# A change to a kernel

A Trainium2 kernel in raw Bass. Each change is traced through the code before it is run; then its result is given, and at the end why.

## The inputs

From the reference program:

~~~python
kernel_name = 'mk_recurrent_d1_jaxref_r8_23be85'
~~~

The reference program's inputs, by name, type and shape:

~~~text
L0_attn_hidden_states: float32 [2, 1024, 512]
L0_attn_w_qkv: float32 [1536, 512]
L0_attn_q_ln_w: float32 [512]
L0_attn_q_ln_b: float32 [512]
L0_attn_k_ln_w: float32 [512]
L0_attn_k_ln_b: float32 [512]
L0_attn_w_out: float32 [512, 512]
L0_ffn_lora_A: float32 [8, 16, 512]
L0_ffn_lora_B: float32 [8, 512, 16]
L0_ffn_W: float32 [512, 512]
L0_ffn_bias: float32 [512]
L0_ffn_lora_weights: float32 [8]
~~~

## The kernel

This version passes the check below. Parts that the changes do not touch are left out, as marked.

~~~python
from contextlib import ExitStack
import concourse.bass as bass
from concourse import mybir
F32 = mybir.dt.float32
F32R = mybir.dt.float32r
BF16 = mybir.dt.bfloat16
ALU = mybir.AluOpType
ACT = mybir.ActivationFunctionType
AX = mybir.AxisListType
P = 128
B, S, D = 2, 1024, 512
H = 32
HD = D // H
DC = D // P
TILES = B * S // P
GT = 4
GROUPS = TILES // GT
SB = S // P
CLIP = 8.0
LN_EPS = 1e-5
NR, LR = 8, 16
LORA_SCALE = 32 / LR
QH = 4
QUADS = B * H // QH
BUFS = 3
PARTS = 3
N_ALIBI = 4 * PARTS
HALF = 64
TERMS = [(0, 0), (0, 1), (1, 0)]
R_DOT = N_ALIBI
R_MAX = R_DOT + len(TERMS) * HD
K_MAX = R_MAX
R_LOW = R_MAX + 2
K_EXP = R_LOW + 1
CW = 512
MASKED = -1e30
TB = 4
assert K_EXP <= HALF
UNITS = [(1, kb) for kb in (0, 7, 1, 6, 2, 5, 3, 4)] + [(0, kb) for kb in (0, 3, 1, 2)]
NU, NU1 = 12, 8
NPROB = 4
LAG = 2
def unit_cols(u):
    c, kb = UNITS[u]
    q0 = max(CW * c, P * kb)
    return q0, CW * (c + 1) - q0
def is_diag(u):
    c, kb = UNITS[u]
    return kb >= 4 * c
def unit_pairs(u):
    return 2 if unit_cols(u)[1] > CW // 2 else 1
DIAG1 = sum(is_diag(u) for u in range(NU1))
DIAG = sum(is_diag(u) for u in range(NU))
def diag_before(u):
    return sum(is_diag(x) for x in range(u))
MAX = [[(0, 0, 0), (0, 4, 1), (1, 0, 0), (1, 4, 1)], [(0, 1, 0), (1, 1, 0)],
       [(0, 2, 0)], [(1, 2, 0)], [(0, 3, 0)], [(1, 3, 0)],
       [(0, 4, 0)], [(1, 4, 0)], [(0, 5, 0)], [(1, 5, 0)], [(0, 5, 1), (1, 5, 1)], [(0, 6, 0)], [(1, 6, 0)],
       [(0, 6, 1)], [(1, 6, 1)], [(0, 7, 0)], [(1, 7, 0)], [(0, 7, 1)], [(1, 7, 1)]]
NMAX, END0, END1 = len(MAX), 5, len(MAX) - 1
def piece_cols(qb, kc):
    return min(CW, P * (qb + 1) - CW * kc)
HEAD = 9
TURN_R, NRED = 18, NMAX + 1
FIRST, LAST = QUADS, 0
def slot_at(r):
    i = HEAD + r - (r > TURN_R)
    return 1 + i // NMAX, i % NMAX
def slot_of_end(end):
    return next(r for r in range(NRED) if r != TURN_R and slot_at(r)[1] == end)
def has_slot(left, r):
    return r == TURN_R or slot_at(r)[0] <= left or left == LAST and r in WO_SLOTS
def has_unit(left, u):
    return left < FIRST if u < NU1 else left >= 1
def spread():
    out, done, cols = [], 0, [unit_cols(u)[1] for u in range(NU)]
    for u in range(NU):
        at = [sum(cols[:u]) + cols[u] * (j + 1) / 2 for j in range(2)]
        for a in at:
            upto = round(NRED * a / sum(cols))
            out.append(range(done, upto))
            done = upto
    return out
SPREAD = spread()
assert SPREAD[-1].stop == NRED
def after_slot(r):
    return min(NU - 1, next((u for u in range(1, NU) if SPREAD[2 * u - 1].stop > r), NU - 1))
ROWS_U = [after_slot(slot_of_end(end) + 2) for end in (END0, END1)]
ROWS_Q = [slot_at(slot_of_end(end))[0] for end in (END0, END1)]
assert ROWS_U[0] != ROWS_U[1]
HEAD_ROWS = int(HEAD > END0)
U_TAKE1 = NU1 - 1 + LAG
U_TAKE0 = LAG - 1
WO_SLOTS = (0, 1)
RING = 7
def places():
    exp_at, rows_at, red_at, owner, n_exp = {}, {}, {}, {}, 0
    at = 0
    for u in range(NU):
        for c in range(2):
            if ROWS_U[c] == u:
                rows_at[c], owner[at] = at, ("exp", n_exp)
                at, n_exp = at + 1, n_exp + 1
        for j in range(2):
            if j < unit_pairs(u):
                exp_at[u, j] = at
                for g in range(2):
                    owner[at] = ("exp", n_exp)
                    at, n_exp = at + 1, n_exp + 1
            for r in SPREAD[2 * u + j]:
                red_at[r] = at
                for g in range(2):
                    owner[at] = ("red", 2 * r + g)
                    at += 1
    return exp_at, rows_at, red_at, owner, n_exp
EXP_AT, ROWS_AT, RED_AT, OWNER, FULL_E = places()
PLACES = -(-len(OWNER) // RING) * RING
FULL_X = FULL_E - 2
def has_rows(left, c):
    return ROWS_Q[c] <= left
def has_place(left, at):
    if at not in OWNER:
        return False
    kind, number = OWNER[at]
    if kind == "red":
        return has_slot(left, number // 2)
    if at in ROWS_AT.values():
        return has_rows(left, 0 if ROWS_AT[0] == at else 1)
    return has_unit(left, max(u for (u, j), first in EXP_AT.items() if first <= at))
def count(left, kind, at=PLACES):
    return sum(OWNER[x][0] == kind for x in range(at) if has_place(left, x))
def exp_base(n, left):
    if left == FIRST:
        return HEAD_ROWS
    if left == LAST:
        return HEAD_ROWS + count(FIRST, "exp") + (QUADS - 2) * FULL_E + count(1, "exp") + FULL_E - count(2, "exp")
    return n * FULL_E + HEAD_ROWS + count(FIRST, "exp")
def red_base(n, left):
    if left == FIRST:
        return HEAD
    if left == LAST:
        return HEAD + (QUADS - 1) * NRED + count(1, "red") // 2
    return (n + 1) * NRED + HEAD
def unit_base(n, left):
    if left == FIRST:
        return 0
    return n * (FULL_X // 2) + sum(unit_pairs(u) for u in range(NU1, NU))
def pairs_before(left, u):
    return sum(unit_pairs(x) for x in range(u) if has_unit(left, x))
assert count(BUFS, "exp") == FULL_E == count(2, "exp") and count(2, "red") == 2 * NRED
assert all(has_place(FIRST, at) for at in range(PLACES - 2 * RING, PLACES) if at in OWNER)
def build(nc, x_in, w_qkv, q_w, q_b, k_w, k_b, w_out, lora_a, lora_b, ffn_w, ffn_bias, lora_w, alibi, out):
    with ExitStack() as ctx:
        sem = lambda name: ctx.enter_context(nc.semaphore(name))
        sb = lambda name, shape, dt: ctx.enter_context(nc.sbuf_tensor(name, shape, dt))
        scratch = {(t, part): nc.dram_tensor(f"{t}{part + 1}_scratch", [B, D, S], F32R, kind="Internal").ap()
                   for t in "qk" for part in range(2)}
        alibi_r = nc.dram_tensor("alibi_scratch", [2, H, N_ALIBI, S], F32R, kind="Internal").ap()
        psum = ctx.enter_context(nc.psum_tensor("psum", [P, 8, 512], F32))
        bank = [psum[:, i, :] for i in range(8)]
        v_all = sb("v_all", [P, QUADS, SB, QH * HD], F32)
        z_all = sb("z_all", [P, TILES, D], F32)
        ident = sb("ident", [P, P], F32)
        mask_q = [sb(f"mask_q{i}", [P, 2 * P], BF16) for i in range(2)]
        mask_k = [sb(f"mask_k{i}", [P, 2, 2 * P], BF16) for i in range(2)]
        qT0 = sb("qT0", [P, 2, S], F32R)
        kT0 = sb("kT0", [P, 2, S], F32R)
        ones = sb("ones", [2, P], F32)
        low = [sb(f"low_{t}", [1, S], F32) for t in "qk"]
        turner = Turner(nc, sem, sb, [bank[6], bank[7]], ident, scratch)
        quad_in = QuadLoads(sem, scratch, alibi, alibi_r, ones, low)
        project_stage(nc, sem, bank, turner, quad_in, v_all, z_all, ident, mask_q, mask_k, qT0, kT0, ones,
                      x_in, w_qkv, q_w, q_b, k_w, k_b, lora_a, lora_b, ffn_w, ffn_bias, lora_w)
        attn = v_all
        at = [turner.full[i][:, :, :].rearrange("p a t -> p (a t)") for i in range(2)]
        staged = sem("staged")
        av = attn[:, :, :, :].rearrange("p (b m) k f -> p b m k f", b=B)
        def stage(pool, n, i, t):
            pool.tensor_copy(at[t % 2].rearrange("p (m f) -> p m f", f=QH * HD),
                             av[:, bass.ds((i >> 1) % B, 1), :, bass.ds((i % 2) * TB + t, 1), :]
                             .rearrange("p a m k f -> p (a m k) f")).then_inc(staged, 1)
        qT = [qT0] + [sb(f"qT{i}", [P, 2, S], F32R) for i in range(1, BUFS)]
        kT = [kT0] + [sb(f"kT{i}", [P, 2, S], F32R) for i in range(1, BUFS)]
        assert (QUADS - 1) % BUFS == 0
        wo_hi = kT[1][:, :, :].rearrange("p a (b d) -> p (a b) d", d=D)
        wo_lo = qT[1][:, :, :].rearrange("p a (b d) -> p (a b) d", d=D)
        attend_stage(nc, sem, bank, turner, quad_in, qT, kT, v_all, ident, mask_q, mask_k, attn, w_out, wo_hi, wo_lo, stage)
        combine_stage(nc, sem, bank, x_in, wo_hi, wo_lo, z_all, at, staged, stage, ident, out)
class Turner:
    UP = 4
    FULL0, LO0, STORE0 = 4, 2, 32
    def __init__(self, nc, sem, sb, qk_bank, ident, scratch):
        self.nc, self.qk_bank, self.ident, self.scratch = nc, qk_bank, ident, scratch
        self.qk = [sb(f"qk{i}", [P, 2, 2, D], F32) for i in range(2)]
        self.full = [sb(f"full{i}", [P, 2, 2 * P], F32) for i in range(2)]
        self.part = [[sb(f"part{x + 1}_{i}", [P, 2, 2 * P], F32R) for i in range(2)] for x in range(2)]
        self.ln = sb("ln", [P, 4, DC], F32)
        self.qk_norm = sem("qk_norm")
        self.qk_turned = sem("qk_turned")
        self.qk_full = sem("qk_full")
        self.qk_hi = sem("qk_hi")
        self.qk_lo = sem("qk_lo")
        self.qk_store = [sem(f"qk_stored{i}") for i in range(2)]
    def tensor(self, pe, n, par, k, pair):
        pe.wait_ge(self.qk_norm, (n >> 2) * 2 + 2)
        pe.wait_ge(self.qk_full, 2 * n - 2 + self.FULL0)
        for x in range(2):
            c = 2 * (k % 2) + x
            for t in range(2):
                mm = pe.transpose(self.qk_bank[par][:, (2 * x + t) * P:(2 * x + t + 1) * P],
                                  self.qk[pair][:, k // 2, t, c * P:(c + 1) * P], self.ident[:, :])
        mm.then_inc(self.qk_turned, 1)
    def scalar(self, act, n, par, k, pair):
        i = k // 2
        act.wait_ge(self.qk_turned, n + 1)
        act.wait_ge(self.qk_lo, n - 1 + self.LO0)
        act.wait_ge(self.qk_store[par], (n >> 1) * 32 + self.STORE0)
        for x in range(2):
            c = 2 * (k % 2) + x
            act.activation(self.full[par][:, x, :], self.qk_bank[par][:, x * 2 * P:(x + 1) * 2 * P], ACT.Identity,
                           bias=self.ln[:, 2 * i + 1, c:c + 1], scale=self.ln[:, 2 * i, c:c + 1]).then_inc(self.qk_full, 1)
        act.wait_ge(self.qk_full, 2 * n + 2 + self.FULL0)
        act.activation(self.part[0][par][:, :, :], self.full[par][:, :, :], ACT.Copy).then_inc(self.qk_hi, 1)
    def gpsimd(self, pool, n, par, k, pair):
        pool.wait_ge(self.qk_hi, n + 1)
        pool.tensor_tensor(self.part[1][par][:, :, :], self.full[par][:, :, :], self.part[0][par][:, :, :].bitcast(F32),
                           ALU.subtract).then_inc(self.qk_lo, 1)
    def sync(self, sp, n, par, k, pair):
        t, c0 = "qk"[k // 2], 2 * (k % 2)
        row, tok = (n >> 4) % B, (n >> 2) % 4
        for x, (ready, start) in enumerate(((self.qk_hi, 0), (self.qk_lo, self.LO0))):
            sp.wait_ge(ready, n + 1 + start)
            dst = self.scratch[t, x][bass.ds(row, 1), c0 * P:(c0 + 2) * P, bass.ds(tok * 2 * P, 2 * P)].bitcast(F32)
            sp.dma_start(dst.rearrange("a (c p) t -> p (a c) t", p=P), self.part[x][par][:, :, :].bitcast(F32))\
              .then_inc(self.qk_store[par], 16)
    def last_pair(self, k):
        return (TILES // 2 - 1) * self.UP + k, k % 2, k, 1
    def stored(self, sp, tiles):
        for par in range(2):
            sp.wait_ge(self.qk_store[par], tiles * 32 + self.STORE0)
class QuadLoads:
    SEM = 16 * 2 * 2 * (len(TERMS) + 1)
    def __init__(self, sem, scratch, alibi, alibi_r, ones, low):
        self.scratch, self.alibi, self.alibi_r, self.ones, self.low = scratch, alibi.bitcast(BF16), alibi_r, ones, low
        self.loaded = [sem(f"qk_loaded{i}") for i in range(BUFS)]
        self.ones_in = sem("ones_in")
        self.ones_set = sem("ones_set")
        self.alibi_in = sem("alibi_in")
    def convert_alibi(self, pool):
        pool.dma_start(self.alibi_r.rearrange("t h r s -> (t h r) s"), self.alibi.rearrange("t h r s -> (t h r) s"))\
            .then_inc(self.alibi_in, 16)
    def load(self, sp, n, s, q, k):
        for tile, t in ((k, 1), (q, 0)):
            for g in range(2):
                r0 = HALF * g
                rows = self.alibi_r[t].bitcast(F32).rearrange("(m p g) r s -> g m r p s", p=2, g=2)[g]
                sp.dma_start(tile[r0:r0 + N_ALIBI, :, :].bitcast(F32), rows[bass.ds(n % (H // QH), 1)]
                             .rearrange("a r p s -> (a r) p s")).then_inc(self.loaded[s], 16)
                for j, term in enumerate(TERMS):
                    src = self.scratch["qk"[t], term[t]].bitcast(F32).rearrange("b (m p g d) s -> g (b m) d p s", p=2, g=2, d=HD)[g]
                    r1 = r0 + R_DOT + HD * j
                    sp.dma_start(tile[r1:r1 + HD, :, :].bitcast(F32), src[bass.ds(n, 1)].rearrange("a d p s -> (a d) p s"))\
                      .then_inc(self.loaded[s], 16)
    def low_rows(self, pool):
        for t in range(2):
            for b in range(SB):
                value = -2.0 ** (6 + 112 - 32 * b) if t == 0 else 2.0 ** (32 * b - 112)
                pool.memset(self.low[t][:, b * P + t * HALF:b * P + (t + 1) * HALF], value).then_inc(self.ones_set, 1)
                pool.memset(self.low[t][:, b * P + (1 - t) * HALF:b * P + (2 - t) * HALF], 0.0).then_inc(self.ones_set, 1)
    ROWS_SET = 1 + 4 * SB
    ROWS_IN = 16 * 2 * 3
    def load_rows(self, sp, q, k):
        for g in range(2):
            r0 = HALF * g + R_MAX
            sp.dma_start(k[r0:r0 + 2, :, :].bitcast(F32).rearrange("r p (a t) -> r (p a) t", t=P),
                         self.ones[:, :].unsqueeze(1).broadcast_to([2, 2 * SB, P])).then_inc(self.ones_in, 16)
            for tile, t in ((q, 0), (k, 1)):
                r1 = HALF * g + R_LOW
                sp.dma_start(tile[r1:r1 + 1, :, :].bitcast(F32), self.low[t][:, :].unsqueeze(1).broadcast_to([1, 2, S]))\
                    .then_inc(self.ones_in, 16)
def project_stage(nc, sem, bank, turner, quad_in, v_all, z_all, ident, mask_q, mask_k, qT0, kT0, ones,
                  x_in, w_qkv, q_w, q_b, k_w, k_b, lora_a, lora_b, ffn_w, ffn_bias, lora_w):
    WG = 4
    with ExitStack() as ctx:
        sb = lambda name, shape, dt: ctx.enter_context(nc.sbuf_tensor(name, shape, dt))
# ... lines 286 to 338 left out
        UP = turner.UP
        LORA, SMALL = 16 * (1 + DC + 1), 16 * 5
        PREP = len(prep_bank)
        vt = v_all[:, :, :, :].rearrange("p (b m) k f -> p b m k f", b=B)
        def groups(eng, body):
            body(0, True, False)
            with eng.Fori(1, GROUPS - 1) as g:
                body(g, False, False)
            body(GROUPS - 1, False, True)
        def units(g, t, first, unit):
            if not (first and t < 2):
                for x in range(2):
                    k = 2 * (t % 2) + x
                    unit((g * 2 + t // 2 - 1) * UP + k, k % 2, k, 1 - t // 2)
        with nc.Block() as block:
            @block.sync
            def _(sp):
                def load_w(g):
                    sp.dma_start(w_raw[g], w_src[g].rearrange("(t p) d -> p t d", p=P)).then_inc(w_in_sem[g], 16)
                def load_x(t):
                    sp.dma_start(xt[:, t, :], xr[t]).then_inc(x_in_sem[t], 16)
# ... lines 360 to 375 left out
                def body(g, first, last):
                    for t in range(GT):
                        if not last:
                            sp.wait_ge(x_turned, g * GT + t + 1)
                            sp.dma_start(xt[:, t, :], xr[bass.ds(g * GT + GT + t, 1)].rearrange("a p d -> (a p) d")).then_inc(x_in_sem[t], 16)
                        units(g, t, first, lambda *unit: turner.sync(sp, *unit))
                        if last and t == 1:
                            turner.stored(sp, SB)
                            sp.wait_ge(quad_in.alibi_in, 16)
                            quad_in.load(sp, 0, 0, qT0, kT0)
                            sp.wait_ge(quad_in.ones_set, quad_in.ROWS_SET)
                            quad_in.load_rows(sp, qT0, kT0)
# ... lines 388 to 396 left out
                def put(m, row, at, fill):
                    pool.affine_select(out=m, in_=m, compare_op=ALU.not_equal, fill=fill, base=-at,
                                       pattern=[[1, m.shape[1]]], channel_multiplier=-row).then_inc(consts, 1)
# ... lines 400 to 414 left out
                def body(g, first, last):
                    for t in range(GT):
                        units(g, t, first, lambda *unit: turner.gpsimd(pool, *unit))
# ... lines 418 to 421 left out
                def weights_hi(g):
                    for n in range(g * DC, (g + 1) * DC):
                        act.wait_ge(w_turned, n + 1)
                        act.activation(wt_hi[:, n % DC, g * D:(g + 1) * D], prep_bank[n % PREP][:, :], ACT.Copy).then_inc(w_hi_done, 1)
                def x_deviation(n):
                    act.wait_ge(x_stat, n + 1)
                    act.activation(sd[:, 2:3], mv[:, 2, 1:2], ACT.Sqrt, bias=eps[:, 0:1]).then_inc(x_sd, 1)
                def x_split(n, par):
                    act.wait_ge(x_turned, n + 1)
                    act.activation(xT_hi[par][:, :, :], turn_bank[par][:, :].rearrange("p (c t) -> p c t", c=DC),
                                   ACT.Copy).then_inc(x_hi, 1)
# ... lines 433 to 441 left out
                def body(g, first, last):
                    for t in range(GT):
                        n = g * GT + t
                        nxt = not (last and t == GT - 1)
                        if nxt:
                            x_deviation(n + 1)
                        units(g, t, first, lambda *unit: turner.scalar(act, *unit))
                        act.wait_ge(qk_stat, n + 1)
                        act.activation(sd[:, 0:2], mv[:, 0:2, 1], ACT.Sqrt, bias=eps[:, 0:1]).then_inc(qk_sd, 1)
                        if nxt:
                            x_split(n + 1, (t + 1) % 2)
# ... lines 453 to 473 left out
                def turn_x(n, t):
                    pe.wait_ge(x_norm, n + 1)
                    for c in range(DC):
                        mm = pe.transpose(turn_bank[t % 2][:, c * P:(c + 1) * P], xt[:, t, c * P:(c + 1) * P], ident[:, :])
                    mm.then_inc(x_turned, 1)
                def project(n, t, which, signal):
                    wcols = slice(which * D, (which + 1) * D)
                    terms = [(xT_hi, wt_hi), (xT_hi, wt_lo), (xT_lo, wt_hi)]
                    for j, (a, w) in enumerate(terms):
                        for c in range(DC):
                            mm = pe.matmul(out_bank[which], a[t % 2][:, c, :], w[:, c, wcols],
                                           start=(j == 0 and c == 0), stop=(j == 2 and c == DC - 1))
                    mm.then_inc(signal, 1)
# ... lines 487 to 524 left out
            def _(v):
# ... lines 526 to 528 left out
                CHAIN = 5
                chained = [0]
                def chain(ins, base):
                    chained[0] += 1
                    ins.then_inc(dve, 1)
                    v.wait_ge(dve, base + chained[0])
                def stats(slot, src, base):
                    chain(v.bn_stats(st[:, slot, :], src), base)
                    v.sem_inc(waited, 1)
                    return v.bn_aggr(mv[:, slot, :], st[:, slot, :])
                def x_stats(t, k, base):
                    v.wait_ge(x_in_sem[t], 16 * k)
                    stats(2, xt[:, t, :], base).then_inc(x_stat, 1)
                def x_normalise(n, t, base):
                    v.wait_ge(x_sd, n + 1)
                    chain(v.reciprocal(rs[:, 2:3], sd[:, 2:3]), base)
                    v.tensor_scalar(xt[:, t, :], xt[:, t, :], mv[:, 2, 0:1], rs[:, 2:3], ALU.subtract, ALU.mult).then_inc(x_norm, 1)
                def x_split(n, par):
                    v.wait_ge(x_hi, n + 1)
                    v.tensor_tensor(xT_lo[par][:, :, :], turn_bank[par][:, :].rearrange("p (c t) -> p c t", c=DC),
                                    xT_hi[par][:, :, :].bitcast(F32), ALU.subtract).then_inc(x_lo, 1)
                def weights_lo(g):
                    for n in range(g * DC, (g + 1) * DC):
                        v.wait_ge(w_hi_done, n + 1)
                        v.tensor_tensor(wt_lo[:, n % DC, g * D:(g + 1) * D], prep_bank[n % PREP][:, :],
                                        wt_hi[:, n % DC, g * D:(g + 1) * D].bitcast(F32), ALU.subtract).then_inc(w_lo_done, 1)
# ... lines 555 to 611 left out
def attend_stage(nc, sem, bank, turner, quad_in, qT, kT, v_all, ident, mask_q, mask_k, attn, w_out, wo_hi, wo_lo, stage):
    with ExitStack() as ctx:
        sb = lambda name, shape, dt: ctx.enter_context(nc.sbuf_tensor(name, shape, dt))
# ... lines 615 to 642 left out
        ROWS_SEM = 16 * 4
        ROWS0, PV0 = 64, 16
        turn_after = {0: 0, 1: 1, 2: 2, 3: 3}
        HRING = RING - 1
        def steps(eng, step):
            step(-1, BUFS - 1, -1, FIRST)
            with eng.Fori(0, QUADS // BUFS - 1) as i:
                for s in range(BUFS):
                    step(i * BUFS + s, s, i, BUFS)
            for n in range(QUADS - QUADS % BUFS - BUFS, QUADS):
                step(n, n % BUFS, n // BUFS, QUADS - 1 - n)
        def unit_number(n, left, u):
            return u - NU1 if left == FIRST else n * NU + (NU - NU1) + u
        def masked_number(n, left, u):
            return diag_before(u) - DIAG1 if left == FIRST else n * DIAG + (DIAG - DIAG1) + diag_before(u)
        def exp_number(n, left, at):
            return exp_base(n, left) + count(left, "exp", at)
        with nc.Block() as block:
            @block.sync
            def _(sp):
                def send_rows(s, c):
                    for g in range(2):
                        for p in range(2):
                            r = HALF * g + R_MAX
                            j = 16 * g + 8 * p
                            sp.dma_start(qT[s][r:r + 2, p, c * CW:(c + 1) * CW].bitcast(F32).rearrange("x (b t) -> x b t", t=P),
                                         mrow[c][j:j + 8, :]).then_inc(m_in[c], 16)
# ... lines 670 to 682 left out
                def step(n, s, i, left):
                    for c in sorted(range(2), key=lambda c: ROWS_U[c]):
                        if has_rows(left, c):
                            sp.wait_ge(exp_done, exp_number(n, left, ROWS_AT[c]) + 1)
                            send_rows((s + ROWS_Q[c]) % BUFS, c)
                    if BUFS <= left < FIRST:
                        sp.wait_ge(exp_done, exp_number(n, left, EXP_AT[NU1 - 1, unit_pairs(NU1 - 1) - 1]) + 2)
                        quad_in.load(sp, n + BUFS, s, qT[s], kT[s])
# ... lines 691 to 702 left out
                def copy_v(n, s):
                    pool.tensor_copy(vq[s][:, :, :, 0:HD], v_all[:, bass.ds(n, 1), :, :]
                                     .rearrange("p a k (h d) -> p (a k) h d", h=QH)).then_inc(v_copied, 1)
# ... lines 706 to 723 left out
            def _(act):
                def copy_rows(c, number, src):
                    act.wait_ge(rows_out, number + 1)
                    act.activation(mrow[c][:, :], src[0:32, 0:P], ACT.Copy).then_inc(exp_done, 1)
# ... lines 728 to 730 left out
                if HEAD_ROWS:
                    copy_rows(0, 0, ring[2 * HEAD % HRING])
                def take_output(n, left, u, c):
                    act.wait_ge(pv_done, unit_number(n, left, u) + 1 + PV0)
                    act.activation(oT[c][:, :], out_t[:, :], ACT.Copy).then_inc(o_taken, 1)
                def take_weights(n, left, slots):
                    for r in slots:
                        for x in range(2):
                            if left == LAST and r in WO_SLOTS:
                                act.wait_ge(red_out[x], red_base(n, left) + r + 1)
                                act.activation(wo_hi[:, 2 * r + x, :], ring[(RED_AT[r] + x) % RING], ACT.Copy).then_inc(wo_hi_done, 1)
# ... lines 742 to 768 left out
            def _(pe):
                pe.sem_inc(pv_done, PV0)
                def bank_free(n, left, at):
# ... lines 772 to 782 left out
                    if of == FIRST and back < 0:
                        uses = [x for x in range(2 * HEAD + HEAD_ROWS) if x % HRING == at % RING]
                        if at % RING < HRING and uses:
                            if uses[-1] == 2 * HEAD:
                                pe.wait_ge(exp_done, 1)
                            else:
# ... lines 789 to 799 left out
                    def mask(j, g, dst, cols, start, stop):
                        rows = slice(HALF * g, HALF * (g + 1))
                        src = mask_k[j][rows, g, 2 * P - cols:2 * P]
                        if len(dst.shape) == 3:
                            src = src.unsqueeze(1).broadcast_to([HALF, n, cols])
                        return pe.matmul(dst, mask_q[j][rows, P * g:P * (g + 1)], src, start=start, stop=stop)
# ... lines 806 to 854 left out
                def turn_rows(c, q, dst):
                    pe.wait_ge(m_cols[c], q + 1)
                    pe.transpose(dst[0:32, 0:P], mcol[c][:, :, :, :, :].bitcast(F32).rearrange("p g a x b -> p (g a x b)"),
                                 ident[:, :]).then_inc(rows_out, 1)
                def turn_output(n, left):
                    for c in range(2):
                        at = RED_AT[TURN_R] + c
                        bank_free(n, left, at)
                        if left == FIRST:
                            pe.transpose(ring[at % RING][:, 0:P], ident[:, :], ident[:, :]).then_inc(red_out[c], 1)
                            continue
                        pe.wait_ge(o_taken, 2 * n + 1 + c)
                        for b in range(4):
                            mm = pe.transpose(ring[at % RING][:, b * P:(b + 1) * P], oT[c][:, b * P:(b + 1) * P], ident[:, :])
                        mm.then_inc(red_out[c], 1)
                def turn_out_weights(n, left, r):
                    pe.wait_ge(wo_in, 16)
                    for x in range(2):
                        at = RED_AT[r] + x
                        bank_free(n, left, at)
                        dc = 2 * r + x
                        for t in range(4):
                            mm = pe.transpose(ring[at % RING][:, t * P:(t + 1) * P], wo_raw[:, t, dc * P:(dc + 1) * P], ident[:, :])
                        mm.then_inc(red_out[x], 1)
                pe.wait_ge(loaded[0], LOADS)
                for r in range(HEAD):
                    def head_free(g):
                        if 2 * r + g >= HRING:
                            pe.wait_ge(red_done, 2 * r + g - HRING + 1)
# ... lines 884 to 886 left out
                if HEAD_ROWS:
                    pe.wait_ge(red_done, 2 * HEAD - HRING + 1)
                    turn_rows(0, 0, ring[2 * HEAD % HRING])
                pe.wait_ge(turner.qk_full, turner.UP * TILES + turner.FULL0)
                pe.wait_ge(quad_in.ones_in, quad_in.ROWS_IN * BUFS)
                def step(n, s, i, left):
                    def slots(which):
                        for r in which:
                            if r == TURN_R:
                                turn_output(n, left)
                            elif left == LAST and r in WO_SLOTS:
                                turn_out_weights(n, left, r)
                            elif has_slot(left, r):
                                quad, k = slot_at(r)
                                if k == 0:
                                    pe.wait_ge(loaded[(s + quad) % BUFS], (i + 1 + (s + quad) // BUFS) * LOADS)
                                maxima_slot((s + quad) % BUFS, MAX[k], [ring[(RED_AT[r] + g) % RING] for g in range(2)],
                                            lambda g: bank_free(n, left, RED_AT[r] + g))
# ... lines 905 to 929 left out
            def _(v):
# ... lines 931 to 943 left out
                def split(c, chain, slots):
                    v.wait_ge(red_done, 2 * slots)
                    if c == 1:
                        v.tensor_tensor(top[:, :, :, 4:8], top[:, :, :, 4:8], top[:, :, :, 8:12], ALU.max).then_inc(m_chain, 1)
                        chain += 1
                        v.wait_ge(m_chain, chain)
                    m = top[:, :, :, 4 * c:4 * c + 4]
                    hi, lo = (mcol[c][:, :, :, x, :] for x in range(2))
                    v.tensor_scalar(hi, m, -1.0, None, ALU.mult).then_inc(m_chain, 1)
                    v.wait_ge(m_chain, chain + 1)
                    v.scalar_tensor_tensor(out=lo, in0=m, scalar=-1.0, in1=hi.bitcast(F32), op0=ALU.mult, op1=ALU.subtract)\
                     .then_inc(m_cols[c], 1)
                def normalise(n, slot, banks):
                    for c in range(2):
                        v.wait_ge(red_out[c], slot + 1)
                        o = banks[c].rearrange("p (b h x) -> p b h x", b=4, h=QH)
                        v.reciprocal(inv[:, 4 * c:4 * c + 4, :], o[:, :, :, HD]).then_inc(inv_done, 1)
                        v.wait_ge(inv_done, 2 * n + c + 1)
                        dst = attn[:, bass.ds(n, 1), 4 * c:4 * c + 4, :].rearrange("p a b (h d) -> p (a b) h d", h=QH)
                        v.tensor_tensor(dst, o[:, :, :, 0:HD], inv[:, 4 * c:4 * c + 4, :].unsqueeze(3).broadcast_to([P, 4, QH, HD]),
                                        ALU.mult).then_inc(red_done, 1)
                def reduce(slot, banks, quad, k):
                    maxima(slot, banks, MAX[k])
                    if k == END0:
                        split(0, 3 * quad, slot + 1)
                    if k == END1:
                        split(1, 3 * quad + 1, slot + 1)
                for r in range(HEAD):
                    reduce(r, [ring[(2 * r + g) % HRING] for g in range(2)], 0, r)
                def step(n, s, i, left):
                    for r in range(NRED):
                        if not has_slot(left, r):
                            continue
                        slot = red_base(n, left) + count(left, "red", RED_AT[r]) // 2
                        banks = [ring[(RED_AT[r] + g) % RING] for g in range(2)]
                        if r == TURN_R:
                            if left == FIRST:
                                for c in range(2):
# ... lines 982 to 994 left out
def combine_stage(nc, sem, bank, x_in, wo_hi, wo_lo, z_all, at, staged, stage, ident, out):
    with ExitStack() as ctx:
        sb = lambda name, shape, dt: ctx.enter_context(nc.sbuf_tensor(name, shape, dt))
# ... lines 998 to 1017 left out
        def tiles(eng, step):
            with eng.Fori(0, TILES // TB - 1) as i:
                for t in range(TB):
                    step(i * TB + t, i, t, TB)
            i = TILES // TB - 1
            for t in range(TB):
                step(i * TB + t, i, t, TB - 1 - t)
        with nc.Block() as block:
            @block.sync
            def _(sp):
                for t in range(2):
                    sp.dma_start(xc[t][:, :], xr[t]).then_inc(x_loaded[t], 16)
                def step(n, i, t, left):
                    sp.wait_ge(y_done, n + 1 + Y0)
                    sp.dma_start(yr[bass.ds(n, 1)].rearrange("a p d -> (a p) d"), y[t % 2][:, :]).then_inc(y_stored[t % 2], 16)
                    if left >= 2:
                        sp.dma_start(xc[t % 2][:, :], xr[bass.ds(n + 2, 1)].rearrange("a p d -> (a p) d")).then_inc(x_loaded[t % 2], 16)
                tiles(sp, step)
                for t in range(2):
                    sp.wait_ge(y_stored[t], 16 * TILES // 2 + 16)
            @block.gpsimd
            def _(pool):
                def step(n, i, t, left):
                    if left:
                        pool.wait_ge(a_turned, n + A0)
                        stage(pool, n + 1, i + (t + 1) // TB, (t + 1) % TB)
                tiles(pool, step)
            @block.scalar
            def _(act):
                def cut(n, t):
                    act.wait_ge(a_turned, n + 1 + A0)
                    act.activation(aT_hi[t % 2][:, :, :], turn_bank[t % 2][:, :].rearrange("p (c t) -> p c t", c=DC),
                                   ACT.Copy).then_inc(a_hi, 1)
                cut(0, 0)
                def step(n, i, t, left):
                    act.wait_ge(y_done, n - 1 + Y0)
                    act.activation(gate[t % 2][:, :], z_all[:, bass.ds(n, 1), :].rearrange("p a d -> p (a d)"),
                                   ACT.Silu).then_inc(gated, 1)
                    if left:
                        cut(n + 1, t + 1)
# ... lines 1058 to 1062 left out
                def turn_tile(n, t):
                    pe.wait_ge(staged, n + 1)
                    for c in range(DC):
                        mm = pe.transpose(turn_bank[t % 2][:, c * P:(c + 1) * P], at[t % 2][:, c * P:(c + 1) * P], ident[:, :])
                    mm.then_inc(a_turned, 1)
                turn_tile(0, 0)
                def step(n, i, t, left):
                    if left:
                        turn_tile(n + 1, t + 1)
                    pe.wait_ge(a_hi, n + 1)
                    pe.wait_ge(a_lo, n + 1)
                    pe.wait_ge(multiplied, n - 1 + MUL0)
                    for j, (a, w) in enumerate([(aT_hi, wo_hi), (aT_hi, wo_lo), (aT_lo, wo_hi)]):
                        for c in range(DC):
                            mm = pe.matmul(out_bank[t % 2][:, :], a[t % 2][:, c, :], w[:, c, :],
                                           start=(j == 0 and c == 0), stop=(j == 2 and c == DC - 1))
                    mm.then_inc(projected, 1)
# ... lines 1080 to 1086 left out
                def cut(n, t):
                    v.wait_ge(a_hi, n + 1)
                    v.tensor_tensor(aT_lo[t % 2][:, :, :], turn_bank[t % 2][:, :].rearrange("p (c t) -> p c t", c=DC),
                                    aT_hi[t % 2][:, :, :].bitcast(F32), ALU.subtract).then_inc(a_lo, 1)
                cut(0, 0)
                def step(n, i, t, left):
                    if left:
                        cut(n + 1, t + 1)
                    v.wait_ge(projected, n + 1)
                    v.wait_ge(gated, n + 1)
                    v.tensor_tensor(prod[t % 2][:, :], out_bank[t % 2][:, :], gate[t % 2][:, :], ALU.mult).then_inc(multiplied, 1)
                    v.wait_ge(multiplied, n + 1 + MUL0)
                    v.wait_ge(x_loaded[t % 2], (i * 2 + t // 2) * 16 + 16)
                    v.wait_ge(y_stored[t % 2], (i * 2 + t // 2) * 16 + 16)
                    v.tensor_tensor(y[t % 2][:, :], prod[t % 2][:, :], xc[t % 2][:, :], ALU.add).then_inc(y_done, 1)
                tiles(v, step)
_INS = ['L0_attn_hidden_states', 'L0_attn_w_qkv', 'L0_attn_q_ln_w', 'L0_attn_q_ln_b', 'L0_attn_k_ln_w', 'L0_attn_k_ln_b',
# ... lines 1104 to 1120 left out
def kernel(**inputs):
# ... lines 1122 to 1127 left out
    for name in _INS:
        a = _np.ascontiguousarray(inputs[name])
        arrays[f"in_{name}_dram"] = a
        args.append(nc.dram_tensor(f"in_{name}_dram", a.shape, _mybir.dt.from_np(a.dtype), kind="ExternalInput").ap())
    rows = alibi_rows()
    arrays["alibi_dram"] = rows
    args.append(nc.dram_tensor("alibi_dram", rows.shape, _mybir.dt.uint16, kind="ExternalInput").ap())
    args.append(nc.dram_tensor("out_0_dram", (B, S, D), _mybir.dt.float32, kind="ExternalOutput").ap())
# ... lines 1136 to 1139 left out
~~~

## The check

Each version is built for the chip and then run in the instruction-level simulator with its race detector on. The run must end, and the outputs must be finite and agree with the reference within bounds. A version can fail by a data race, a semaphore race, a deadlock, NaN or inf, wrong values, a read of memory that it has not written, or a refusal by the build. The simulator fills memory that was never written with NaN and refuses most reads of bytes that still belong to an earlier tile. The race detector takes semaphore waits and drains, with what follows from them, as order. Queue order serves between TensorE's matmuls and transposes, except in the row-tile case below; on another engine it does not order a compute instruction's write after an earlier compute instruction's read, whatever the distance. It also counts as data races, when nothing orders them, two engines on one PSUM bank and 32-partition quadrant, reads included; two matmuls from different row tiles of one tiling mode into one bank and quadrant; and two Pool instructions in which different Q7 cores both read or both write the same 16 partitions, the cores being counted from each operand's start partition. A wait on an engine's compute instruction covers its earlier compute instructions. Most reads of SBUF or PSUM bytes last written under another tensor's name are refused, padding included.

## Change 1, to the kernel above

~~~diff
--- before.py
+++ after.py
@@ -60,8 +60,8 @@
 NMAX, END0, END1 = len(MAX), 5, len(MAX) - 1
 def piece_cols(qb, kc):
     return min(CW, P * (qb + 1) - CW * kc)
-HEAD = 9
-TURN_R, NRED = 18, NMAX + 1
+HEAD = 4
+TURN_R, NRED = 16, NMAX + 1
 FIRST, LAST = QUADS, 0
 def slot_at(r):
     i = HEAD + r - (r > TURN_R)
~~~

### Trace

1. Hunk, first line: `HEAD` goes from 9 to 4, touching the prologue maxima slots, `HEAD_ROWS`, `slot_at`, `ROWS_U`, `ROWS_Q`, and the bases for `red_done` and `exp_done`. Second line: `TURN_R` goes from 18 to 16, touching the slot where `turn_output` and `normalise` run and the ring banks it takes. Shapes stay.

2. Slot map. `MAX` has 19 entries, so NMAX=19, END0=5, END1=18, NRED=20. Now `i = 4 + r - (r > 16)`: r=0..14 are quad 1, k=4..18; r=15 is quad 2, k=0; r=17, 18, 19 are k=1, 2, 3. END0 falls at r=1 and END1 at r=14, both quad 1, so ROWS_Q=[1,1] and HEAD_ROWS=0.

3. SPREAD. The unit columns are 512,128,512,256,512,384,512,512,512,128,384,256, sum 4608. The unit stops are 2,3,5,6,8,10,12,14,17,17,19,20. Unit 8 gets r=14,15 after j=0 and r=16 after j=1; unit 9 gets none; unit 10 gets 17 and 18. `after_slot(3)`=3 and `after_slot(16)`=9, so ROWS_U=[3,9] and that assert holds.

4. Do the other asserts hold? There are 20 pairs, so 42 exp places with the rows, plus 40 red, 82 in all; PLACES=84. Units 0..7 with one row take 28+28+1=57 places, so places 70 and up belong to units 8 or later. `count(2, "red")` is 40. Every printed assert closes.

5. Are the rows ready for their readers? c=0 units of quad n+1 are 8..11 in step n, and its rows are turned at unit 3 after END0 at r=1. c=1 rows are turned at unit 9 after r=14 and used from unit 0 of step n+1. In step -1 both belong to quad 0. `send_rows` writes partition rows 60..61 of each half, outside the 60 rows `QuadLoads.load` writes. Placement is sound; the m_in waits are left out.

6. Bases. red_base for LAST is 4+15*20+count(1,"red")//2, and 15 full steps precede the left=1 step, which has 15 maxima slots plus the turn. `red_done` agrees. exp_base now counts both rows at left=1 through has_rows, with no head row. These close.

7. Could `split` read or overwrite `top` unordered? Per quad the chain is still END0 then END1, with m_chain values 3q and 3q+1. The m_chain wait in `split(1)` covers the `split(0)` reads before the next k=0; the next `split(0)` wait comes before k=6 rewrites columns 4 and up. That closes.

8. Head banks: 2*HEAD=8 uses over HRING=6. `uses[-1] == 2 * HEAD` is never met in range(8), which fits having no head row. Bank 6 is behind the qk_full wait.

9. The moved turn. In step -1 it transposes `ident` and skips o_taken, so it passes. In step 0, `turn_output` does `pe.wait_ge(o_taken, 2 * n + 1 + c)`: 1 for c=0, 2 for c=1. Who raises o_taken to 2? `take_output` for c=1, after `act.wait_ge(pv_done, unit_number(n, left, u) + 1 + PV0)`.

10. When does c=1 finish? Its units are 0..7 of step n. `U_TAKE1 = NU1 - 1 + LAG` = 9 places the take at unit 9, and `U_TAKE0 = LAG - 1` = 1 matches unit 11 plus two, modulo 12. So weights times V for unit u run two units later, and unit 7's run at unit 9. The apply_v call in `step` is left out, but both constants agree on this lag.

11. Where is the turn? Before, r=18 sat in unit 10 after j=1, behind unit 9. Now r=16 sits in unit 8. TensorE reaches the wait for o_taken>=2 in unit 8 of step 0, while the matmul that raises pv_done for unit 7 stands in unit 9, behind that wait. The Trainium skill's tensor page gives matmuls program order; only LDWEIGHTS is pulled ahead, so this matmul cannot slip past.

12. Could ScalarE supply the count otherwise? o_taken for c=0 at unit 1 gives 1, enough for c=0 only. The take for c=1 needs pv_done from unit 7. ScalarE's unit 9 also has the c=1 row copy, which needs `rows_out` from a `turn_rows` also behind the wait. No printed increment breaks the cycle.

13. The remaining place, LAST: WO_SLOTS 0 and 1 stay distinct from 16, and kT[1]/qT[1] were last used by quad 13. No separate fault there.

14. Weighing: layout, counts and asserts survive. The turn for quad 0 waits in unit 8 for an output completed in unit 9 of the same queue, on every schedule. Forecast: a hang in step 0. The remaining doubt is the unprinted placement of apply_v.

Verdict before the run: it deadlocks (chance of passing: 9 in 100).

### Result

The version deadlocked.

~~~text
DeadlockException: Deadlock detected!
simulate(): machine quiescent with 15 timeline(s) still parked — deadlock:
  Core 0: PE waits for ACT, ACT waits for PE.
  The program has branches, so an instruction said to be still to come may never run.
  Core 0: PE is stuck at I-4927 (Matmult, kernel.py:868): o_taken (Sem167) is 1 and must be >= 2. ACT I-3357 (Activation, kernel.py:735) adds 1 on each pass of its loop, and ACT is stuck in that loop at I-3472; 13 more instructions would add to it.
  Core 0: ACT is stuck at I-3472 (Activation, kernel.py:727): rows_out (Sem160) is 3 and must be >= 4. PE I-4654 (Matmult, kernel.py:857) adds 1 on each pass of its loop, and PE is stuck in that loop at I-4927; 11 more instructions would add to it.
  Core 0: PL is stuck at I-3034 (EventSemaphore, just before kernel.py:717): exp_done
~~~

## Trying a fix

Step 11 found it: PE I-4927, the turn of slot 16 in unit 8, needs `o_taken` 2 and sees 1. ACT I-3472 waits for `rows_out` 4, which PE supplies in unit 9. Only `TURN_R` 16 is at fault; slot 17, in unit 10, is the earliest cure.

~~~diff
--- before.py
+++ after.py
@@ -62,5 +62,5 @@
     return min(CW, P * (qb + 1) - CW * kc)
 HEAD = 4
-TURN_R, NRED = 16, NMAX + 1
+TURN_R, NRED = 17, NMAX + 1
 FIRST, LAST = QUADS, 0
 def slot_at(r):
~~~

Slot 17 follows the first pair of unit 10, so the unit 9 row turn and, likely, the weights times V of unit 7 are queued ahead of the `o_taken` wait. `HEAD` stays 4, END1 stays at slot 14 and `ROWS_U` stays [3, 9]; the place counts do not move. The remaining risk is a left-out wait or bank use that the shorter head upsets and the deadlock hid. A pass is likely. Chance of passing: 83 in 100.

The patched version passed the check.

The pass confirms that a turn at slot 17 ends the hang with `HEAD` at 4; the patched version was not run on a chip. It cures the fault by placing the turn later in the queues and adds no wait. It gives up one of the two slots by which the change moved the turn forward. No run shows where weights times V of unit 7 stand; the forecast, which says likely, infers it from two constants, since those lines are left out. The try's claim that only `TURN_R` 16 is at fault is not shown either: `HEAD` = 4 moved the c=1 row turn from unit 7 to unit 9, and the reported cycle runs through it. With `HEAD` at 9, a turn at slot 16 would hang by the inferred lag.

## Why change 1 failed

In-order queues decide the case: a wait may count only increments that can come without work placed behind it in the same queue. The rule follows from the code's waits and from the Trainium skill's tensor page, which step 11 cites. Before the change `TURN_R` = 18 protected these lines, since it put the turn in unit 10, behind the c=1 row turn, which stood in unit 7 with `HEAD` = 9, and later than the take in unit 9. A chip would hang as well; the failing version was not run on one.

The trace in hindsight. The forecast was right, by the real cause. Steps 9 to 12 decided it and hold, apart from the inferred lag of step 10, on which step 11 leans; step 12 even named the `rows_out` wait at which ACT is parked. The recount gives the same stops (unit 8 ends at 17, unit 10 at 19), `ROWS_U` = [3, 9] and 82 places.

Step 10 inferred the lag of weights times V from two constants, with `apply_v` left out. The message confirms the place of the hang and a whole cycle through the row copy, but not that lag. Step 7's column claims rest on the unprinted `maxima`. Its claim that columns 4 and up are rewritten only from k=6 is likely too wide, since `MAX[0]` already holds the pieces `(0, 4, 1)` and `(1, 4, 1)`; if these go to columns 8 and up, the wait inside `split(1)` covers the only printed read of them. The patched version keeps `HEAD = 4` with `TURN_R` = 17, so for the simulator its pass supports what steps 4 to 8 and 13 say of `HEAD`, but it does not test the slot map with 16.

To carry over. When a constant moves a step within a software-pipelined queue, recompute which unit it lands in and compare it with the unit where the awaited result is produced and taken, including other waits on the consumer engine that need later work of the same queue.
